# A change to a kernel

A Trainium2 kernel in raw Bass. Each change is traced through the code before it is run; then its result is given, and at the end why.

## The inputs

From the reference program:

~~~python
kernel_name = 'mk_recurrent_d2_jaxref_r8_5f2796'
~~~

The reference program's inputs, by name, type and shape:

~~~text
L0_attn_x: float32 [8, 512, 128]
L0_attn_down_w: float32 [128, 64]
L0_attn_down_b: float32 [64]
L0_attn_up_w: float32 [64, 128]
L0_attn_up_b: float32 [128]
L0_attn_norm1_w: float32 [64]
L0_attn_norm2_w: float32 [128]
L0_attn_qkv1_w: float32 [32, 96]
L0_attn_qkv1_b: float32 [96]
L0_attn_proj1_w: float32 [32, 32]
L0_attn_proj1_b: float32 [32]
L0_attn_rpb1: float32 [19, 8]
L0_attn_qkv2_w: float32 [32, 96]
L0_attn_qkv2_b: float32 [96]
L0_attn_proj2_w: float32 [32, 32]
L0_attn_proj2_b: float32 [32]
L0_attn_rpb2: float32 [39, 8]
L0_attn_ffn_w1: float32 [128, 256]
L0_attn_ffn_b1: float32 [256]
L0_attn_ffn_w2: float32 [256, 128]
L0_attn_ffn_b2: float32 [128]
L0_ffn_gate_w: float32 [8, 128]
L0_ffn_gate_b: float32 [8]
L0_ffn_w1: float32 [8, 256, 128]
L0_ffn_b1: float32 [8, 256]
L0_ffn_w3: float32 [8, 256, 128]
L0_ffn_b3: float32 [8, 256]
L0_ffn_w2: float32 [8, 128, 128]
L0_ffn_b2: float32 [8, 128]
L0_ffn_sw1: float32 [256, 128]
L0_ffn_sb1: float32 [256]
L0_ffn_sw3: float32 [256, 128]
L0_ffn_sb3: float32 [256]
L0_ffn_sw2: float32 [128, 128]
L0_ffn_sb2: float32 [128]
L1_attn_wq: float32 [128, 128]
L1_attn_wk: float32 [128, 128]
L1_attn_wv: float32 [128, 128]
L1_attn_wo: float32 [128, 128]
L1_attn_pope_bias: float32 [16, 8]
L1_ffn_ln_weight: float32 [128]
L1_ffn_router_w: float32 [128, 8]
L1_ffn_w1: float32 [8, 128, 352]
L1_ffn_w3: float32 [8, 128, 352]
L1_ffn_w2: float32 [8, 352, 128]
~~~

## The kernel

This version passes the check below. Parts that the changes do not touch are left out, as marked.

~~~python
from contextlib import ExitStack
import numpy as np
import concourse.bass as bass
from concourse import mybir
F32 = mybir.dt.float32
F32R = mybir.dt.float32r
I32 = mybir.dt.int32
ALU = mybir.AluOpType
ACT = mybir.ActivationFunctionType
AX = mybir.AxisListType
B, T, D = 8, 512, 128
NT = T // 128
TILES = B * NT
E = 8
WIN = (10, 20)
# ... lines 16 to 27 left out
BLK = 512
NBLK = (2 * B * T + E * (BLK - 1)) // BLK
SLOTS = NBLK * BLK
# ... lines 31 to 34 left out
FF = 352
FCH = [(0, 128), (128, 128), (256, 96)]
NCH = len(FCH)
PARTS = NBLK * NCH
V_W = H1 * (HD1 + 1) + 32 - (HD1 + 1)
SROWS = 48
UNITS = 2 * B
STEPS = 32
TAIL_AT = {1: 0, 3: 1, 5: 2, 7: 3, 9: 4, 11: 5, 13: 6}
PASS_AT = (2, 6, 12, 16)
LEAD = 20
def plan0():
# ... lines 47 to 56 left out
    for b in range(B + 1):
        for n in range(FRONT):
# ... lines 59 to 68 left out
            if b < B and n == 9:
                out.append(("split", b))
    while passed < PASSES + 3:
        out.append(("pass", passed))
# ... lines 73 to 138 stand in the diff
        if what == "norm":
            uses.append(("xnt", a[0]))
        elif what == "route":
            uses.append(("prefix",))
# ... lines 143 to 146 left out
    return {use: n for n, use in enumerate(uses)}
def turns1(plan):
    uses = []
    for what, *a in plan:
        if what == "norm":
# ... lines 152 to 173 stand in the diff
        "logits down gpair lpair y qkv S aux_full xit_tp "
        "logits1 h0_full h1_full ms st pv y1",
    "ScalarE":
        "init_a lexp qkv_sb wexp0 wexp1 h3g h3l th yev sqs0 xit split_hi gth "
        "lexp1 xrh sexp soft ex oe y1ev gth1",
    "GpSimd":
        "rstd rstd_xi rstd0 pstep wsub1 wpv1 rstd1 emb_k sl init_p",
    "VectorE":
        "init_v stats xn xi_raw xi_sq xi prod S_sb wmax0 wmax1 wsub0 wsum0 wsum1 wpv0 wout0 wout1 "
        "lsub hot eb pos gw gused lused gg lc a x1 h0 s_done split_lo gsum x0 step "
        "stats1 xn1 h lsub1 hot1 eb1 pos1 gw1 emb_q hi lo mx m2 fused ot gsum1 out",
    "the last reader of a shared bank":
        "aux_free h0_free h1_free",
# ... lines 187 to 193 stand in the diff
    with ctx:
        sem = {n: ctx.enter_context(nc.semaphore(n)) for n in " ".join(SIGNALS.values()).split()}
        def sb(name, shape, dt=F32, where=ctx):
            return where.enter_context(nc.sbuf_tensor(name, shape, dt))
        XS0D = nc.dram_tensor("XS0D", (SLOTS, D), F32, kind="Internal").ap()
        XS1D = nc.dram_tensor("XS1D", (SLOTS, D), F32, kind="Internal").ap()
        Y0D = nc.dram_tensor("Y0D", (SLOTS, D), F32, kind="Internal").ap()
        Y1D = nc.dram_tensor("Y1D", (SLOTS, D), F32, kind="Internal").ap()
        W1SD = nc.dram_tensor("W1SD", (E, 128, 4 * FF), F32, kind="Internal").ap()
        blocks = lambda d: d.rearrange("(j p t) d -> j p t d", p=128, t=NT)
        X = sb("X", [128, TILES, 128])
        XN = sb("XN", [128, TILES, 128])
        XNT = sb("XNT", [128, B, T])
        IDENT = sb("IDENT", [128, 128])
        ONES = sb("ONES", [128, 128])
# ... lines 209 to 212 left out
        LNW = sb("LNW", [128, 1])
        ROUTW = sb("ROUTW", [128, E])
        WATT = sb("WATT", [128, 6, 128])
        TRIG = sb("TRIG", [128, 4, T])
# ... lines 217 to 231 left out
        with ExitStack() as one:
# ... lines 233 to 244 left out
            ROWS = sb0("ROWS", [1, 3, 128])
            ALROW = sb0("ALROW", [1, 128])
            RPB = [sb0(f"RPB{r}", [128, 2 * WIN[r] - 1]) for r in range(2)]
            BIAS = [sb0(f"BIAS{r}", [128, WIN[r], WIN[r]]) for r in range(2)]
# ... lines 249 to 255 left out
            WB = sb0("WB", [128, 4, WB_W])
# ... lines 257 to 288 left out
        KS = sb1("KS", [128, 3, 4, T], F32R)
        V = sb1("V", [128, 2, NT, V_W])
        MAG = sb1("MAG", [128, 4, T])
        EH = sb1("EH", [128, 4, T])
# ... lines 293 to 299 left out
        A4 = sb1("A4", [128, 3, T])
        YE1 = sb1("YE1", [128, 2, NT, 128])
        XS1 = sb1("XS1", [128, 2, NT, 128])
        W2 = sb1("W2", [128, 2, NCH, 128])
# ... lines 304 to 307 left out
        XRH = sb1("XRH", [128, 2, T], F32R)
        XRL = sb1("XRL", [128, 2, T], F32R)
        WH = sb1("WH", [128, 2, 4, FF], F32R)
        TH1 = sb1("TH1", [128, 2, T])
        SL = sb1("SL", [128, 2, T])
        YGF = A4[:, 0:2, :].rearrange("p k (t d) -> p k t d", t=NT)
        PS = ctx.enter_context(nc.psum_tensor("PS", [128, 8, 512], F32))
        first, second = plan0(), plan1()
        AUX, SHARED = turns0(first), turns1(second)
# ... lines 317 to 320 left out
        def bc(ap, shape, axis):
            return ap.unsqueeze(axis).to_broadcast(shape)
# ... lines 323 to 325 left out
        def bank_filled(eng, *use):
            n = SHARED[use]
            eng.wait_ge(sem[f"h{n % 2}_full"], n // 2 + 1)
            return PS[:, 5 + n % 2, :], sem[f"h{n % 2}_free"]
        def layer0_over(eng):
            eng.wait_ge(sem["s_done"], B)
            eng.wait_ge(sem["yev"], PASSES)
# ... lines 333 to 338 left out
        def _(sp):
            x_t = A["x"].rearrange("(g p) d -> p g d", p=128)
            y_t = A["y"].rearrange("(b t p) d -> b p t d", b=B, t=NT)
            def load(dst, src, name):
                sp.dma_start(dst, src).then_inc(sem[name], 16)
# ... lines 344 to 367 left out
            sp.wait_ge(sem["init_p"], 1)
# ... lines 369 to 382 left out
            def passing(k):
                j = k - B + 2
                if 0 <= j < NBLK:
                    if j == 0:
                        sp.wait_ge(sem["eb"], 1)
                    if j >= 4:
                        sp.wait_ge(sem["y"], B + j - 4 + 1)
# ... lines 390 to 392 left out
                    if j == 0:
                        sp.wait_ge(sem["sent"], 16 * 2 * TILES)
                    if j >= 2:
                        sp.wait_ge(sem["aux_full"], AUX["xs", B + j - 2] + 1)
                    load(XS[:, j % 2], blocks(XS0D)[j], f"xs{j % 2}")
                j = k - B - 3
                if 0 <= j < NBLK:
                    sp.wait_ge(sem["yev"], B + j + 1)
                    load(blocks(Y0D)[j], YE[:, j % 2], f"sto{j % 2}")
            def split(e):
                sp.wait_ge(sem["split_lo"], e + 1)
# ... lines 404 to 411 left out
                elif what == "split":
                    split(*a)
# ... lines 414 to 421 stand in the diff
                    sp.wait_ge(sem[part], b + 1)
                    for dst, at, low in ((QS, 0, (0, 0, 1)), (KS, 2, (0, 1, 0))):
                        for r in range(3):
                            for par in range(2):
                                row = 64 * par + 16 * r
# ... lines 427 to 429 left out
            def turn(u):
                for part in range(2):
                    sp.wait_ge(sem["m2"], 2 * u + part + 1)
                    for par in range(2):
                        row = 64 * par + SROWS + part
                        at = 32 * (u % 2) + 4 * par
                        load(QS[row:row + 1, u % 3].bitcast(F32), M2[at:at + 4, part, :], f"mst{u % 3}")
            def weights(j):
                e = sp.value_load(EB[1][0:1, j:j + 1], min_val=0, max_val=E - 1)
                load(WH[:, j % 2].rearrange("p s f -> p (s f)").bitcast(F32),
# ... lines 440 to 473 stand in the diff
            sp.wait_ge(sem["stored"], 16 * B)
        @block.tensor
        def _(pe):
            def signal(ins, name):
                ins.then_inc(sem[name], 1)
# ... lines 479 to 488 left out
            def turned(out, src):
                for t in range(NT):
                    ins = pe.transpose(out[:, 128 * t:128 * t + 128], src[:, t, :], IDENT[:])
                return ins
# ... lines 493 to 496 left out
            def norm(b):
# ... lines 498 to 500 left out
            def down(b):
                pe.wait_ge(sem["aux_free"], AUX["xnt", b] + 1)
                signal(tok_matmul(tiles(LG[0], b), XNT[:, b], GATEW[:]), "logits")
# ... lines 504 to 526 left out
                        pe.wait_ge(sem["prod"], NCHUNK * b + c + 1)
# ... lines 528 to 533 left out
            def tail(b, k):
                if k == 0:
                    bank = aux("proj", b)
# ... lines 537 to 566 left out
            def passing(k):
                if k < PASSES:
# ... lines 569 to 575 left out
                    for pair, (used, full) in enumerate((("gused", "gpair"), ("lused", "lpair"))):
                        if k:
                            pe.wait_ge(sem[used], k)
                        for m in range(2):
                            at = 128 * (2 * pair + m)
                            ins = pe.matmul(PS[:, 2 * pair + m, :], w[:, at:at + 128], x, start=True, stop=True)
                        signal(ins, full)
                if B <= k + 1 < PASSES:
                    j = k + 1 - B
                    out = aux("xs", k + 1)
                    pe.wait_ge(sem[f"xs{j % 2}"], 16 * (j // 2 + 1))
                    signal(turned(out, XS[:, j % 2]), "aux_full")
                p = k - 2
                if 0 <= p < PASSES:
                    pe.wait_ge(sem["a"], p + 1)
                    if p:
                        pe.wait_ge(sem["yev"], p)
                    else:
                        pe.wait_ge(sem["lsub"], 1)
                    w, row = (WS0, ROWS[:, 2]) if p < B else (WB[:, (p - B) % 4], B2R[:, (p - B) % 4])
# ... lines 596 to 620 left out
            def bank(*use):
                n = SHARED[use]
                if n >= 2:
                    pe.wait_ge(sem[f"h{n % 2}_free"], n // 2)
                return PS[:, 5 + n % 2, :], f"h{n % 2}_full"
            def norm1(b):
                out, full = bank("xnt", b)
                pe.wait_ge(sem["xn1"], b + 1)
                signal(turned(out, X1N[:, b % 2]), full)
            def logits1(b):
# ... lines 631 to 641 stand in the diff
            def row_max(u, i):
                s = STEPS * u + i
                hp, t, par = i // 8, i // 2 % 4, i % 2
                if i == 0:
                    pe.wait_ge(sem[f"stk{u % 3}"], 16 * 12 * (u // 3 + 1))
# ... lines 647 to 651 left out
            def turn(u):
                out, full = bank("turn", u)
                pe.wait_ge(sem["mx"], STEPS * (u + 1))
# ... lines 655 to 657 left out
            def attend(m):
                u, n = divmod(m, 8)
                g, k = divmod(n, NT)
                pe.wait_ge(sem["ex"], 4 * m + 4)
                if n == 0:
                    filled = SHARED["v", u // 2]
                    pe.wait_ge(sem[f"h{filled % 2}_free"], filled // 2 + 1)
                if k == 0 and m:
                    pe.wait_ge(sem["oe"], 2 * u + g)
                for a in range(4):
                    at = (8 * (u % 2) + 4 * g + a) * (HD1 + 1)
                    ins = pe.matmul(PS[32 * a:32 * a + 32, 4, :], V[:, u // 2 % 2, k, at:at + 32], P[:, m % 2, a, :],
                                    start=k == 0, stop=k == NT - 1)
                signal(ins, "pv")
            def scores(u, i):
                n, half = divmod(i, 2)
                g, k = divmod(n, NT)
# ... lines 675 to 680 stand in the diff
                        pe.wait_ge(sem["ex"], s - 1)
                    rows = slice(64 * (a % 2), 64 * (a % 2) + SROWS + 2)
# ... lines 683 to 732 stand in the diff
                elif what == "logits":
                    logits1(*a)
                elif what == "route":
                    out, full = bank("prefix")
# ... lines 737 to 743 left out
                    row_max(*a)
                elif what == "turn":
# ... lines 746 to 753 stand in the diff
                    out, full = bank("ott", a[0])
                    pe.wait_ge(sem["ot"], 4 * a[0] + 4)
                    signal(turned(out, OT), full)
                elif what == "wo":
                    out, full = bank("wo", a[0])
# ... lines 759 to 766 stand in the diff
                act.activation(*a, **k).then_inc(sem[name], 1)
            def norm(b):
                go("aux_free", XNT[:, b], aux_filled(act, "xnt", b), ACT.Copy)
# ... lines 770 to 789 left out
            def tail(b, k):
# ... lines 791 to 799 left out
                if k in (4, 5):
                    c = k - 4
                    go("aux_free", GL[:, c, :], aux_filled(act, ("ffn1a", "ffn1b")[c], b), ACT.Gelu,
                       bias=FB1[:, c:c + 1])
            def passing(k):
                if k < PASSES:
                    bias = WS0[:, 512:516] if k < B else WB[:, (k - B) % 4, 512:516]
                    for s, (pair, used, done) in enumerate((("gpair", "gused", "h3g"), ("lpair", "lused", "h3l"))):
                        act.wait_ge(sem[pair], k + 1)
                        if k:
                            act.wait_ge(sem[used], k)
# ... lines 811 to 832 left out
            for what, *a in first:
# ... lines 834 to 848 left out
                elif what == "pass":
                    passing(*a)
# ... lines 851 to 875 stand in the diff
                    act.wait_ge(sem["init_p"], 4)
                if b >= 2:
                    act.wait_ge(sem["pv"], 16 * (b - 1))
                heads = V[:, b % 2, :, 0:H1 * (HD1 + 1)].rearrange("p t (h d) -> p t h d", h=H1)
                act.activation(heads[:, :, :, 0:HD1], src.rearrange("p (t h d) -> p t h d", t=NT, h=H1),
                               ACT.Copy).then_inc(free, 1)
            def scores(u, i):
                n, half = divmod(i, 2)
                m = 8 * u + n
                for a in range(2 * half, 2 * half + 2):
                    s = 4 * m + a
                    act.wait_ge(sem["st"], s + 1)
# ... lines 888 to 915 stand in the diff
                    act.wait_ge(sem["gsum"], b + 1)
                    if b:
                        act.wait_ge(sem["x0"], b)
                    go("gth", OTT[:], XNT[:, b], ACT.Tanh, scale=0.5)
                elif what == "norm":
                    src, free = bank_filled(act, "xnt", a[0])
                    act.activation(XNT[:, a[0]], src, ACT.Copy).then_inc(free, 1)
# ... lines 923 to 934 stand in the diff
                    grp = a[0]
                    act.wait_ge(sem["pv"], 4 * grp + 4)
                    if grp >= 2:
# ... lines 938 to 951 stand in the diff
                    if b:
                        act.wait_ge(sem["out"], b)
                    go("gth1", TH1[:, 0, :], A4[:, 2, :], ACT.Tanh, scale=0.5)
        @block.gpsimd
        def _(pool):
            done = {}
            def go(name, ins):
                done[name] = done.get(name, 0) + 1
                ins.then_inc(sem[name], 1)
                pool.wait_ge(sem[name], done[name])
            def rsqrt(dst, src, scale, eps, name):
                go("pstep", pool.tensor_scalar(VAR[:], src, scale, eps, ALU.mult, ALU.add))
# ... lines 964 to 989 left out
            for what, *a in first:
                if what == "stats":
                    b = a[0]
                    pool.wait_ge(sem["stats"], b + 1)
# ... lines 994 to 1010 left out
                elif what == "tail" and a[1] == 2:
                    pool.wait_ge(sem["sqs0"], a[0] + 1)
# ... lines 1013 to 1020 stand in the diff
                var = tiles(MV, b)[:, :, 1]
                for n, (k, c) in enumerate(((1.0, eps), (1.0 + eps, eps * eps))):
                    go("pstep", pool.tensor_scalar(VAR[:], var, k, c, ALU.mult, ALU.add))
# ... lines 1024 to 1030 left out
            for what, *a in second:
# ... lines 1032 to 1038 left out
                elif what == "route":
                    pool.wait_ge(sem["pos1"], 2)
                elif what == "send":
                    g = a[0]
                    for k in range(2):
# ... lines 1044 to 1065 stand in the diff
                        for n in range(2):
                            pool.wait_ge(sem[f"sto1_{n}"], 16 * len(range(n, NBLK, 2)))
                        pool.wait_ge(sem["y1"], PARTS)
# ... lines 1069 to 1072 left out
        def _(dve):
            count = [0]
            def go(name, ins):
                ins.then_inc(sem[name], 1)
            def step(ins):
                count[0] += 1
                ins.then_inc(sem["step"], 1)
                dve.wait_ge(sem["step"], count[0])
# ... lines 1081 to 1098 left out
            def route(L, RT, scale):
                s3 = [128, TILES, E]
                pre = ("", "1")[L]
                dve.wait_ge(sem["logits" + pre], B)
# ... lines 1103 to 1125 left out
                if L:
                    ps, free = bank_filled(dve, "prefix")
                    freed = SHARED["prefix",] // 2 + 1
                else:
                    ps, free = aux_filled(dve, "prefix"), sem["aux_free"]
# ... lines 1131 to 1166 left out
            def combine(b, yg, gw, dst, first_adds, name):
                for k in range(2):
                    for t in range(NT):
# ... lines 1170 to 1173 left out
                        else:
                            ins = dve.scalar_tensor_tensor(dst[:, t], yg[:, k, t], w, dst[:, t], ALU.mult, ALU.add)
# ... lines 1176 to 1224 left out
                        go("prod", dve.tensor_tensor(dst, bc(q, full, 3), bc(kk, full, 2), ALU.mult))
# ... lines 1226 to 1276 left out
                    dve.wait_ge(sem["th"], e + 1)
# ... lines 1278 to 1304 left out
            for what, *a in first:
# ... lines 1306 to 1312 left out
                elif what == "down":
# ... lines 1314 to 1316 left out
                    dve.wait_ge(sem["down"], b + 1)
                    go("xi_raw", dve.tensor_tensor(tiles(XIR, b), ntok(PS[:, 4 + b % 2, 0:256]),
                                                   bc(DOWNB[:], [128, NT, 64], 1), ALU.add))
                elif what == "route":
# ... lines 1321 to 1324 left out
                    dve.wait_ge(sem["init_p"], 3)
# ... lines 1326 to 1329 left out
                elif what == "pass":
                    passing(*a)
# ... lines 1332 to 1361 stand in the diff
                step(dve.scalar_tensor_tensor(g, g, 0.5, s, ALU.mult, ALU.mult))
                go("x0" if done == "gth" else "out", dve.tensor_tensor(tiles(X, b), tiles(X, b), g, ALU.add))
            for what, *a in second:
                if what == "sum":
# ... lines 1366 to 1373 left out
                elif what == "norm":
                    b = a[0]
                    dve.wait_ge(sem["rstd1"], 2 * b + 1)
                    if b >= 2:
                        n = SHARED["xnt", b - 2]
                        dve.wait_ge(sem[f"h{n % 2}_full"], n // 2 + 1)
# ... lines 1380 to 1389 left out
                elif what == "hilo":
                    b = a[0]
                    dve.wait_ge(sem["emb_q"], b + 1)
                    dve.wait_ge(sem["emb_k"], b + 1)
# ... lines 1394 to 1396 left out
                elif what == "max":
                    u, i = a
                    s = STEPS * u + i
                    hp, t, par = i // 8, i // 2 % 4, i % 2
                    dve.wait_ge(sem["ms"], s + 1)
                    if i == 0 and u >= 2:
                        n = SHARED["turn", u - 2]
# ... lines 1404 to 1410 stand in the diff
                        dve.wait_ge(sem[f"mst{(u - 2) % 3}"], 16 * 4 * ((u - 2) // 3 + 1))
                    m2 = M2[32 * (u % 2):32 * (u % 2) + 8]
                    go("m2", dve.tensor_scalar(m2[:, 0, :].bitcast(F32R), src[0:8], -1.0, None, ALU.mult))
                    dve.wait_ge(sem["m2"], 2 * u + 1)
                    dve.scalar_tensor_tensor(m2[:, 1, :].bitcast(F32R), src[0:8], -1.0, m2[:, 0, :],
                                             ALU.mult, ALU.subtract).then_inc(free, 1)
# ... lines 1417 to 1423 stand in the diff
                    den = DEN[:, grp % 2, :].rearrange("p (t a) -> p t a", t=NT)
                    if grp % 4 == 0 and grp:
                        n = SHARED["ott", grp // 4 - 1]
                        dve.wait_ge(sem[f"h{n % 2}_full"], n // 2 + 1)
                    step(dve.reciprocal(den, o[:, :, :, HD1]))
                    dst = OT[:].rearrange("p t (h d) -> p t h d", h=H1)[:, :, 4 * (grp % 4):4 * (grp % 4) + 4]
                    dve.tensor_tensor(dst, o[:, :, :, 0:HD1], bc(den, [128, NT, 4, HD1], 3), ALU.mult).then_inc(free, 1)
# ... lines 1431 to 1438 stand in the diff
                    if b:
                        dve.wait_ge(sem["out"], b)
                    n = SHARED["wo", b]
                    dve.wait_ge(sem[f"h{n % 2}_free"], n // 2 + 1)
# ... lines 1443 to 1445 left out
def kernel(**inputs):
# ... lines 1447 to 1475 left out
    count = np.concatenate([BLK * np.arange(E), np.arange(NBLK)]).astype(np.float32)
    arrays = {
# ... lines 1478 to 1480 left out
        "count": np.tile(count, (128, 1)),
# ... lines 1482 to 1499 left out
    ins, aps = {}, {}
# ... lines 1501 to 1507 left out
~~~

## The check

Each version is built for the chip and then run in the instruction-level simulator with its race detector on. The run must end, and the outputs must be finite and agree with the reference within bounds. A version can fail by a data race, a semaphore race, a deadlock, NaN or inf, wrong values, a read of memory that it has not written, or a refusal by the build. The simulator fills memory that was never written with NaN and refuses most reads of bytes that still belong to an earlier tile.

## Change 1, to the kernel above

~~~diff
--- before.py
+++ after.py
@@ -73,66 +73,106 @@
         passed += 1
     return out
 def plan1():
-    slots = [[] for _ in range(LEAD + 16 * UNITS + 14)]
+    count = LEAD + 16 * UNITS + 16
+    early, late = [[] for _ in range(count)], [[] for _ in range(count)]
     def put(slot, *item):
-        slots[slot].append(item)
+        early[slot].append(item)
+    def after(slot, *item):
+        late[slot].append(item)
     def chain(at, b):
-        put(at, "sum", b)
-        put(at, "get", b + 2) if b + 2 < B else None
-        put(at + 1, "mix", b)
-        put(at + 1, "stats", b)
-        put(at + 2, "norm", b)
-        put(at + 3, "logits", b)
+        after(at, "sum", b)
+        after(at + 1, "mix", b)
+        after(at + 1, "stats", b)
+        if b + 1 < B:
+            after(at + 1, "get", b + 1)
+        after(at + 2, "norm", b)
+        after(at + 3, "logits", b)
     def embed(at, b):
-        put(at, "qk", b, 1)
-        put(at + 1, "qk", b, 0)
-        put(at + 3, "mag", b, 1)
-        put(at + 4, "mag", b, 0)
-        put(at + 6, "hilo", b)
+        for n, par in enumerate((2, 3, 0, 1)):
+            put(at + n, "qk", b, par)
+            put(at + n + 1, "qkev", b, par)
+        put(at + 5, "exp", b)
+        put(at + 6, "ln", b)
+        put(at + 8, "mag", b)
+        put(at + 9, "hilo", b)
     for b in range(1, B):
-        chain(0 if b == 1 else 6 + 6 * (b - 2) + 6, b)
-    put(48, "route")
+        chain(1 if b == 1 else 8 + 6 * (b - 1), b)
+    put(54, "route")
     for g in range(TILES):
-        put(50 + g, "send", g)
-    embed(4, 1)
-    put(11, "stack", 2)
-    put(4, "v", 1)
+        put(56 + g, "send", g)
+    embed(6, 1)
+    put(5, "v", 1)
+    put(6, "vev", 1)
+    put(16, "stack", 2)
     for b in range(2, B):
         embed(32 * b - 21, b)
         put(32 * b - 8, "v", b)
+        put(32 * b - 7, "vev", b)
     for u in range(3, UNITS):
-        put(LEAD + 16 * (u - 2), "stack", u)
+        put(LEAD + 16 * (u - 2) + 2, "stack", u)
     for u in range(UNITS):
         put(16 * u + 16, "turn", u)
+        after(16 * u + 16, "minus", u)
         for g in range(2):
             at = LEAD + 16 * u + 10 + 8 * g
             put(at, "oe", 2 * u + g)
-            put(at + 1, "oq", 2 * u + g)
+            after(at, "oq", 2 * u + g)
+            after(at + 1, "ot", 2 * u + g)
             if u % 2 and g:
-                put(at + 3, "out", u // 2)
+                after(at + 2, "out", u // 2)
+                after(at + 3, "outev", u // 2)
                 put(at + 4, "wo", u // 2)
-    for n in range(PARTS + 5):
-        put(86 + 2 * n, "ff", n - 2)
+                put(at + 5, "woev", u // 2)
+    start = 92
+    for j in range(NBLK):
+        at = start + 2 * (NCH * j) - 2
+        put(at - 2 if j else at, "load", j)
+        after(at, "xs", j)
+        put(at + 1, "xrl", j)
+    for q in range(PARTS):
+        at = start + 2 * q
+        put(at, "h1", q)
+        after(at + 2, "h3", q)
+        after(at + 3, "prod", q)
+        put(at + 5, "down", q)
+        if q % NCH == NCH - 1:
+            put(at + 6, "yev", q // NCH)
     for b in range(B):
-        put(244 + 5 * b if b < B - 1 else len(slots) - 1, "get1", b)
-    out = [("get", 0), ("get", 1), ("sum", 0), ("get", 2), ("mix", 0), ("stats", 0), ("norm", 0), ("logits", 0),
-           ("qk", 0, 1), ("qk", 0, 0), ("v", 0), ("mag", 0, 1), ("mag", 0, 0), ("hilo", 0), ("stack", 0), ("stack", 1)]
-    for f, extra in enumerate(slots):
+        put(start + 2 * PARTS + 9 + 4 * b if b < B - 1 else count - 1, "get1", b)
+        if b < B - 1:
+            after(start + 2 * PARTS + 12 + 4 * b, "sum1", b)
+            put(start + 2 * PARTS + 13 + 4 * b, "mix1", b)
+    out = [("get", 0), ("sum", 0), ("mix", 0), ("stats", 0), ("get", 1), ("norm", 0), ("logits", 0)]
+    for n in (2, 3, 0, 1):
+        out += [("qk", 0, n), ("qkev", 0, n)]
+    out += [("exp", 0), ("ln", 0), ("v", 0), ("vev", 0), ("mag", 0), ("hilo", 0), ("stack", 0), ("stack", 1)]
+    for f in range(count):
         n = f - LEAD
+        if 2 * f < STEPS * UNITS:
+            out.append(("max", 2 * f // STEPS, 2 * f % STEPS))
         if 0 <= n < 16 * UNITS:
             out.append(("scores", n // 16, n % 16))
-        elif n == 16 * UNITS:
-            out.append(("lastpv",))
-        out += [("max", (2 * f + s) // STEPS, (2 * f + s) % STEPS) for s in range(2) if 2 * f + s < STEPS * UNITS]
-        out += extra
-    done = [b for what, *b in out if what == "get1"]
-    assert len(done) == B
-    final = []
-    for item in out:
-        final.append(item)
-        if item[0] == "get1" and item[1]:
-            final += [("sum1", item[1] - 1), ("mix1", item[1] - 1)]
-    return final + [("sum1", B - 1), ("mix1", B - 1)]
+        if n % 2 and 1 <= n // 2 <= 8 * UNITS:
+            out.append(("pv", n // 2 - 1))
+        out += early[f]
+        if 2 * f < STEPS * UNITS:
+            out.append(("max", (2 * f + 1) // STEPS, (2 * f + 1) % STEPS))
+        out += late[f]
+    return readers_first(out + [("sum1", B - 1), ("mix1", B - 1)])
+READER = {"qk": "qkev", "v": "vev", "turn": "minus", "oq": "ot", "out": "outev", "wo": "woev", "h3": "prod", "xs": "xrl"}
+def readers_first(plan):
+    out, held, moved = [], [], set()
+    for item in plan:
+        if item in moved:
+            continue
+        if item[0] in READER or item[0] in ("norm", "route", "h1"):
+            reader = (READER[item[0]], *item[1:]) if item[0] in READER else None
+            if len(held) > 1 and held[-2] not in out and held[-2] is not None:
+                out.append(held[-2])
+                moved.add(held[-2])
+            held.append(reader)
+        out.append(item)
+    return out
 def turns0(plan):
     uses = []
     for what, *a in plan:
@@ -152,22 +192,10 @@
             uses.append(("xnt", a[0]))
         elif what == "route":
             uses.append(("prefix",))
-        elif what == "qk":
-            uses += [("qk", a[0], 2 * a[1] + par) for par in range(2)]
-        elif what in ("v", "turn", "oq"):
-            uses.append((what, a[0]))
         elif what == "out":
             uses.append(("ott", a[0]))
-        elif what == "wo":
-            uses.append(("wo", a[0]))
-        elif what == "ff":
-            q = a[0]
-            if 0 <= q < PARTS:
-                uses.append(("h1", q))
-            if 0 <= q - 1 < PARTS:
-                uses.append(("h3", q - 1))
-            if (q + 2) % NCH == 0 and (q + 2) // NCH < NBLK:
-                uses.append(("xs", (q + 2) // NCH))
+        elif what in ("qk", "v", "turn", "oq", "wo", "h1", "h3", "xs"):
+            uses.append((what, *a))
     return {use: n for n, use in enumerate(uses)}
 SIGNALS = {
     "TensorE":
@@ -187,7 +215,7 @@
     "DMA":
         "x_in0 x_in1 x_in2 x_in3 w_a w_b w_c zero0 zero1 sent wb0 wb1 wb2 wb3 xs0 xs1 sto0 sto1 yg0 yg1 "
         "staged split_out sent1 wh0 wh1 xs1_0 xs1_1 sto1_0 sto1_1 ygf "
-        "stk0 stk1 stk2 mst0 mst1 mst2 stored",
+        "stk0 stk1 stk2 mst0 mst1 mst2 ones stored",
 }
 def build(nc, A):
     ctx = ExitStack()
@@ -414,8 +442,6 @@
             layer0_over(sp)
             def stack(u):
                 b, half = divmod(u, 2)
-                if u == 0:
-                    sp.wait_ge(sem["init_p"], 6)
                 if u >= 3:
                     sp.wait_ge(sem["pv"], 8 * (u - 2))
                 for part, src in (("hi", EH), ("lo", MAG)):
@@ -440,34 +466,33 @@
                      W1SD[bass.ds(e, 1)].rearrange("o p f -> p (o f)"), f"wh{j % 2}")
                 load(W2[:, j % 2].rearrange("p c d -> p (c d)"),
                      A["w2"][bass.ds(e, 1)].rearrange("o p f -> p (o f)"), f"wh{j % 2}")
-            def ff(q):
-                if q == -2:
+            def block_loads(j):
+                if j == 0:
                     sp.wait_ge(sem["eb1"], 1)
-                    weights(0)
+                if j >= 2:
+                    sp.wait_ge(sem["y1"], NCH * (j - 1))
+                weights(j)
+                if j == 0:
                     sp.wait_ge(sem["sent1"], 16 * 2 * TILES)
-                    load(XS1[:, 0], blocks(XS1D)[0], "xs1_0")
-                    load(XS1[:, 1], blocks(XS1D)[1], "xs1_1")
-                    weights(1)
-                j, c = divmod(q + 5, NCH)
-                if c == 0 and 2 <= j < NBLK:
+                if j >= 2:
                     n = SHARED["xs", j - 2]
                     sp.wait_ge(sem[f"h{n % 2}_full"], n // 2 + 1)
-                    load(XS1[:, j % 2], blocks(XS1D)[j], f"xs1_{j % 2}")
-                j, c = divmod(q + 2, NCH)
-                if c == 0 and 2 <= j < NBLK:
-                    sp.wait_ge(sem["y1"], NCH * (j - 1))
-                    weights(j)
-                j, c = divmod(q - 5, NCH)
-                if c == 0 and 0 <= j < NBLK:
-                    sp.wait_ge(sem["y1ev"], j + 1)
-                    load(blocks(Y1D)[j], YE1[:, j % 2], f"sto1_{j % 2}")
+                load(XS1[:, j % 2], blocks(XS1D)[j], f"xs1_{j % 2}")
+            for n in range(2):
+                row = 64 * n + SROWS
+                load(KS[row:row + 2].rearrange("p s h t -> p (s h t)").bitcast(F32).rearrange("p (c d) -> p c d", d=128),
+                     bc(ONES[0:2, :], [2, 12 * NT, 128], 1), "ones")
             for what, *a in second:
                 if what == "stack":
                     stack(*a)
-                elif what == "turn":
+                elif what == "minus":
                     turn(*a)
-                elif what == "ff":
-                    ff(*a)
+                elif what == "load":
+                    block_loads(*a)
+                elif what == "yev":
+                    j = a[0]
+                    sp.wait_ge(sem["y1ev"], j + 1)
+                    load(blocks(Y1D)[j], YE1[:, j % 2], f"sto1_{j % 2}")
                 elif what == "mix1":
                     sp.wait_ge(sem["out"], a[0] + 1)
                     load(y_t[a[0]], tiles(X, a[0]), "stored")
@@ -631,11 +656,9 @@
                 n = SHARED["xnt", b]
                 pe.wait_ge(sem[f"h{n % 2}_free"], n // 2 + 1)
                 signal(tok_matmul(tiles(LG[1], b), XNT[:, b], ROUTW[:]), "logits1")
-            def qk(b, which):
-                for par in range(2):
-                    n = 2 * which + par
-                    out, full = bank("qk", b, n)
-                    signal(pe.matmul(out, WATT[:, n, :], XNT[:, b], start=True, stop=True), full)
+            def qk(b, n):
+                out, full = bank("qk", b, n)
+                signal(pe.matmul(out, WATT[:, n, :], XNT[:, b], start=True, stop=True), full)
             def values(b):
                 out, full = bank("v", b)
                 signal(tok_matmul(ntok(out), XNT[:, b], WATT[:, 4, :]), full)
@@ -675,6 +698,8 @@
                 m = 8 * u + n
                 if i == 0:
                     pe.wait_ge(sem[f"mst{u % 3}"], 16 * 4 * (u // 3 + 1))
+                    if u == 0:
+                        pe.wait_ge(sem["ones"], 32)
                 for a in range(2 * half, 2 * half + 2):
                     s = 4 * m + a
                     if s >= 2:
@@ -683,50 +708,38 @@
                     hp = 2 * g + a // 2
                     signal(pe.matmul(PS[:, 2 + s % 2, :], KS[rows, u % 3, hp, 128 * k:128 * k + 128], QS[rows, u % 3, hp, :],
                                      start=True, stop=True), "st")
-                if half and m:
-                    attend(m - 1)
             def oq(grp):
                 out, full = bank("oq", grp)
                 pe.wait_ge(sem["oe"], grp + 1)
                 for t in range(NT):
                     ins = pe.transpose(out[:, 128 * t:128 * t + 128], OE[:, grp % 2, 128 * t:128 * t + 128], IDENT[:])
                 signal(ins, full)
-            def ff(q):
-                if 0 <= q < PARTS:
-                    j, c = divmod(q, NCH)
-                    f, m = FCH[c]
-                    out, full = bank("h1", q)
-                    if c == 0:
-                        pe.wait_ge(sem[f"wh{j % 2}"], 32 * (j // 2 + 1))
-                        n = SHARED["xs", j]
-                        pe.wait_ge(sem[f"h{n % 2}_free"], n // 2 + 1)
-                    for n, (w, x) in enumerate(((0, XRH), (0, XRL), (2, XRH))):
-                        ins = pe.matmul(out[0:m], WH[:, j % 2, w, f:f + m], x[:, j % 2, :], start=n == 0, stop=n == 2)
-                    signal(ins, full)
-                if 0 <= q - 1 < PARTS:
-                    j, c = divmod(q - 1, NCH)
-                    f, m = FCH[c]
-                    out, full = bank("h3", q - 1)
-                    for n, (w, x) in enumerate(((1, XRH), (1, XRL), (3, XRH))):
-                        ins = pe.matmul(out[0:m], WH[:, j % 2, w, f:f + m], x[:, j % 2, :], start=n == 0, stop=n == 2)
-                    signal(ins, full)
-                j, c = divmod(q + 2, NCH)
-                if c == 0 and j < NBLK:
-                    out, full = bank("xs", j)
-                    pe.wait_ge(sem[f"xs1_{j % 2}"], 16 * (j // 2 + 1))
-                    signal(turned(out, XS1[:, j % 2]), full)
-                if 0 <= q - 2 < PARTS:
-                    j, c = divmod(q - 2, NCH)
-                    m = FCH[c][1]
-                    pe.wait_ge(sem["fused"], q - 1)
-                    if c == 0:
-                        if j:
-                            pe.wait_ge(sem["y1ev"], j)
-                    for t in range(NT):
-                        ins = pe.matmul(PS[:, 7, 128 * t:128 * t + 128], A4[0:m, (q - 2) % 3, 128 * t:128 * t + 128],
-                                        W2[0:m, j % 2, c, :], start=c == 0 and t == 0,
-                                        stop=c == NCH - 1 and t == NT - 1, skip_group_check=True)
-                    signal(ins, "y1")
+            def hidden(which, q):
+                j, c = divmod(q, NCH)
+                f, m = FCH[c]
+                out, full = bank(("h1", "h3")[which], q)
+                if which == 0 and c == 0:
+                    pe.wait_ge(sem[f"wh{j % 2}"], 32 * (j // 2 + 1))
+                    n = SHARED["xs", j]
+                    pe.wait_ge(sem[f"h{n % 2}_free"], n // 2 + 1)
+                for n, (w, x) in enumerate(((which, XRH), (which, XRL), (2 + which, XRH))):
+                    ins = pe.matmul(out[0:m], WH[:, j % 2, w, f:f + m], x[:, j % 2, :], start=n == 0, stop=n == 2)
+                signal(ins, full)
+            def sorted_rows(j):
+                out, full = bank("xs", j)
+                pe.wait_ge(sem[f"xs1_{j % 2}"], 16 * (j // 2 + 1))
+                signal(turned(out, XS1[:, j % 2]), full)
+            def down1(q):
+                j, c = divmod(q, NCH)
+                m = FCH[c][1]
+                pe.wait_ge(sem["fused"], q + 1)
+                if c == 0 and j:
+                    pe.wait_ge(sem["y1ev"], j)
+                for t in range(NT):
+                    ins = pe.matmul(PS[:, 7, 128 * t:128 * t + 128], A4[0:m, q % 3, 128 * t:128 * t + 128],
+                                    W2[0:m, j % 2, c, :], start=c == 0 and t == 0,
+                                    stop=c == NCH - 1 and t == NT - 1, skip_group_check=True)
+                signal(ins, "y1")
             for what, *a in second:
                 if what == "norm":
                     norm1(*a)
@@ -746,8 +759,8 @@
                     turn(*a)
                 elif what == "scores":
                     scores(*a)
-                elif what == "lastpv":
-                    attend(8 * UNITS - 1)
+                elif what == "pv":
+                    attend(*a)
                 elif what == "oq":
                     oq(*a)
                 elif what == "out":
@@ -759,8 +772,14 @@
                     n = SHARED["ott", a[0]]
                     pe.wait_ge(sem[f"h{n % 2}_free"], n // 2 + 1)
                     signal(tok_matmul(ntok(out), OTT, WATT[:, 5, :]), full)
-                elif what == "ff":
-                    ff(*a)
+                elif what == "h1":
+                    hidden(0, *a)
+                elif what == "h3":
+                    hidden(1, *a)
+                elif what == "xs":
+                    sorted_rows(*a)
+                elif what == "down":
+                    down1(*a)
         @block.scalar
         def _(act):
             def go(name, *a, **k):
@@ -851,25 +870,24 @@
                 elif what == "split":
                     split(*a)
             layer0_over(act)
-            def qk(b, which):
-                if which and b:
-                    act.wait_ge(sem[f"stk{(2 * b - 2) % 3}"], 16 * 12 * ((2 * b - 2) // 3 + 1))
-                    act.wait_ge(sem[f"stk{(2 * b - 1) % 3}"], 16 * 12 * ((2 * b - 1) // 3 + 1))
-                for par in range(2):
-                    n = 2 * which + par
-                    src, free = bank_filled(act, "qk", b, n)
-                    act.activation(EH[:, n, :], src, ACT.Relu)
-                    ins = act.activation(MAG[:, n, :], src, ACT.Abs)
-                    ins.then_inc(free, 1)
-            def softplus(b, which):
-                at = slice(2 * which, 2 * which + 2)
-                n = SHARED["qk", b, 2 * which + 1]
-                act.wait_ge(sem[f"h{n % 2}_free"], n // 2 + 1)
-                n = SHARED["qk", b, 2 * which]
-                act.wait_ge(sem[f"h{n % 2}_free"], n // 2 + 1)
-                go("sexp", MAG[:, at], MAG[:, at], ACT.Exp, scale=-1.0)
-                act.wait_ge(sem["sexp"], 2 * b + 2 - which)
-                go("soft", MAG[:, at], MAG[:, at], ACT.Ln, bias=1.0)
+            def relu_abs(b, n):
+                if n == 2 and b:
+                    for u in (2 * b - 2, 2 * b - 1):
+                        act.wait_ge(sem[f"stk{u % 3}"], 16 * 12 * (u // 3 + 1))
+                src, free = bank_filled(act, "qk", b, n)
+                act.activation(EH[:, n, :], src, ACT.Relu)
+                act.activation(MAG[:, n, :], src, ACT.Abs).then_inc(free, 1)
+            def softplus(b, step):
+                for which in (1, 0):
+                    at = slice(2 * which, 2 * which + 2)
+                    if step == "exp":
+                        for n in (2 * which, 2 * which + 1):
+                            used = SHARED["qk", b, n]
+                            act.wait_ge(sem[f"h{used % 2}_free"], used // 2 + 1)
+                        go("sexp", MAG[:, at], MAG[:, at], ACT.Exp, scale=-1.0)
+                    else:
+                        act.wait_ge(sem["sexp"], 2 * b + 2 - which)
+                        go("soft", MAG[:, at], MAG[:, at], ACT.Ln, bias=1.0)
             def values(b):
                 src, free = bank_filled(act, "v", b)
                 if b == 0:
@@ -888,28 +906,25 @@
                     if m >= 2:
                         act.wait_ge(sem["pv"], m - 1)
                     go("ex", P[:, m % 2, a, :], PS[:, 2 + s % 2, :], ACT.Exp, scale=HD1 ** -0.5)
-            def ff(q):
-                if 0 <= q < PARTS:
-                    m = FCH[q % NCH][1]
-                    src, free = bank_filled(act, "h1", q)
-                    if q >= 2:
-                        act.wait_ge(sem["sl"], q - 1)
-                        act.wait_ge(sem["fused"], q - 1)
-                    act.activation(TH1[0:m, q % 2, :], src[0:m], ACT.Tanh, scale=0.5)
-                    act.activation(SL[0:m, q % 2, :], src[0:m], ACT.Copy).then_inc(free, 1)
-                j, c = divmod(q + 2, NCH)
-                if c == 0 and j < NBLK:
-                    src, _ = bank_filled(act, "xs", j)
-                    if j >= 2:
-                        n = SHARED["h3", NCH * (j - 1) - 1]
-                        act.wait_ge(sem[f"h{n % 2}_full"], n // 2 + 1)
-                    go("xrh", XRH[:, j % 2, :], src, ACT.Copy, scale=LNW[:, 0:1])
-                j, c = divmod(q - 4, NCH)
-                if c == 0 and 0 <= j < NBLK:
-                    act.wait_ge(sem["y1"], NCH * (j + 1))
-                    if j >= 2:
-                        act.wait_ge(sem[f"sto1_{j % 2}"], 16 * (j // 2))
-                    go("y1ev", YE1[:, j % 2].rearrange("p t d -> p (t d)"), PS[:, 7, :], ACT.Copy, scale=0.5)
+            def gate(q):
+                m = FCH[q % NCH][1]
+                src, free = bank_filled(act, "h1", q)
+                if q >= 2:
+                    act.wait_ge(sem["sl"], q - 1)
+                    act.wait_ge(sem["fused"], q - 1)
+                act.activation(TH1[0:m, q % 2, :], src[0:m], ACT.Tanh, scale=0.5)
+                act.activation(SL[0:m, q % 2, :], src[0:m], ACT.Copy).then_inc(free, 1)
+            def sorted_rows(j):
+                src, _ = bank_filled(act, "xs", j)
+                if j >= 2:
+                    n = SHARED["h3", NCH * (j - 1) - 1]
+                    act.wait_ge(sem[f"h{n % 2}_full"], n // 2 + 1)
+                go("xrh", XRH[:, j % 2, :], src, ACT.Copy, scale=LNW[:, 0:1])
+            def block_out(j):
+                act.wait_ge(sem["y1"], NCH * (j + 1))
+                if j >= 2:
+                    act.wait_ge(sem[f"sto1_{j % 2}"], 16 * (j // 2))
+                go("y1ev", YE1[:, j % 2].rearrange("p t d -> p (t d)"), PS[:, 7, :], ACT.Copy, scale=0.5)
             for what, *a in second:
                 if what == "sum":
                     b = a[0]
@@ -923,12 +938,12 @@
                 elif what == "route":
                     act.wait_ge(sem["lsub1"], 1)
                     go("lexp1", RT1[:, 1], RT1[:, 0], ACT.Exp)
-                elif what == "qk":
-                    qk(*a)
-                elif what == "v":
+                elif what == "qkev":
+                    relu_abs(*a)
+                elif what == "vev":
                     values(*a)
-                elif what == "mag":
-                    softplus(*a)
+                elif what in ("exp", "ln"):
+                    softplus(*a, what)
                 elif what == "scores":
                     scores(*a)
                 elif what == "oe":
@@ -938,14 +953,18 @@
                         n = SHARED["oq", grp - 2]
                         act.wait_ge(sem[f"h{n % 2}_full"], n // 2 + 1)
                     go("oe", OE[:, grp % 2, :], PS[:, 4, :], ACT.Copy)
-                elif what == "out":
+                elif what == "outev":
                     src, free = bank_filled(act, "ott", a[0])
                     act.activation(OTT[:], src, ACT.Copy).then_inc(free, 1)
-                elif what == "wo":
+                elif what == "woev":
                     src, free = bank_filled(act, "wo", a[0])
                     act.activation(XNT[:, a[0]], src, ACT.Copy).then_inc(free, 1)
-                elif what == "ff":
-                    ff(*a)
+                elif what == "h1":
+                    gate(*a)
+                elif what == "xs":
+                    sorted_rows(*a)
+                elif what == "yev":
+                    block_out(*a)
                 elif what == "sum1":
                     b = a[0]
                     act.wait_ge(sem["gsum1"], b + 1)
@@ -1013,8 +1032,6 @@
                     rsqrt(SCALES[:, 0, 0:NT], SQ[:, 1], 1.0 / 128, 1e-6, "rstd0")
             layer0_over(pool)
             go("init_p", pool.memset(V[:], 1.0))
-            for row in (32, 96):
-                go("init_p", pool.memset(KS[row:row + SROWS - 32 + 2].bitcast(F32), 1.0))
             def scales(b):
                 pool.wait_ge(sem["stats1"], b + 1)
                 eps = 1e-5
@@ -1044,22 +1061,20 @@
                         pool.indirect_dma_start(XS1D, bass.IndirectOffsetOnAxis(POS[1][:, k, g:g + 1], 0), XN[:, g, :],
                                                 None).then_inc(sem["sent1"], 16)
                 elif what == "mag":
-                    b, which = a
-                    if which:
-                        pool.wait_ge(sem["soft"], 2 * b + 1)
-                        mag, rel = MAG[:, 2:4], EH[:, 2:4]
-                        go("pstep", pool.tensor_tensor(mag, mag, rel, ALU.add))
-                        go("emb_k", pool.tensor_tensor(mag, mag, TRIG[:, 2:4], ALU.mult))
-                elif what == "ff":
+                    b = a[0]
+                    pool.wait_ge(sem["soft"], 2 * b + 1)
+                    mag, rel = MAG[:, 2:4], EH[:, 2:4]
+                    go("pstep", pool.tensor_tensor(mag, mag, rel, ALU.add))
+                    go("emb_k", pool.tensor_tensor(mag, mag, TRIG[:, 2:4], ALU.mult))
+                elif what == "h1":
                     q = a[0]
-                    if 0 <= q < PARTS:
-                        m = FCH[q % NCH][1]
-                        n = SHARED["h1", q]
-                        pool.wait_ge(sem[f"h{n % 2}_free"], n // 2 + 1)
-                        sl = SL[0:m, q % 2, :]
-                        th = TH1[0:m, q % 2, :]
-                        go("pstep", pool.tensor_tensor(th, th, sl, ALU.mult))
-                        go("sl", pool.tensor_tensor(sl, th, sl, ALU.add))
+                    m = FCH[q % NCH][1]
+                    n = SHARED["h1", q]
+                    pool.wait_ge(sem[f"h{n % 2}_free"], n // 2 + 1)
+                    sl = SL[0:m, q % 2, :]
+                    th = TH1[0:m, q % 2, :]
+                    go("pstep", pool.tensor_tensor(th, th, sl, ALU.mult))
+                    go("sl", pool.tensor_tensor(sl, th, sl, ALU.add))
                 elif what == "get1":
                     b = a[0]
                     if b == 0:
@@ -1332,30 +1347,26 @@
                 elif what == "split":
                     split(*a)
             layer0_over(dve)
-            def embed(b, which):
-                if which == 0:
-                    dve.wait_ge(sem["soft"], 2 * b + 2)
-                    mag, rel = MAG[:, 0:2], EH[:, 0:2]
-                    step(dve.tensor_tensor(mag, mag, rel, ALU.add))
-                    go("emb_q", dve.tensor_tensor(mag, mag, bc(TRIG[:, 0], [128, 2, T], 1), ALU.mult))
-            def ff(q):
-                if 0 <= q - 1 < PARTS:
-                    m = FCH[(q - 1) % NCH][1]
-                    src, free = bank_filled(dve, "h3", q - 1)
-                    dve.wait_ge(sem["sl"], q)
-                    if q - 1 >= 3:
-                        dve.wait_ge(sem["y1"], q - 3)
-                    dve.tensor_tensor(A4[0:m, (q - 1) % 3, :], src[0:m], SL[0:m, (q - 1) % 2, :], ALU.mult
-                                      ).then_inc(free, 1)
-                    n = SHARED["h3", q - 1]
-                    dve.wait_ge(free, n // 2 + 1)
-                    dve.sem_inc(sem["fused"], 1)
-                j, c = divmod(q + 2, NCH)
-                if c == 0 and j < NBLK:
-                    src, free = bank_filled(dve, "xs", j)
-                    dve.wait_ge(sem["xrh"], j + 1)
-                    dve.scalar_tensor_tensor(XRL[:, j % 2, :], src, LNW[:, 0:1], XRH[:, j % 2, :].bitcast(F32),
-                                             ALU.mult, ALU.subtract).then_inc(free, 1)
+            def embed(b):
+                dve.wait_ge(sem["soft"], 2 * b + 2)
+                mag, rel = MAG[:, 0:2], EH[:, 0:2]
+                step(dve.tensor_tensor(mag, mag, rel, ALU.add))
+                go("emb_q", dve.tensor_tensor(mag, mag, bc(TRIG[:, 0], [128, 2, T], 1), ALU.mult))
+            def prod(q):
+                m = FCH[q % NCH][1]
+                src, free = bank_filled(dve, "h3", q)
+                dve.wait_ge(sem["sl"], q + 1)
+                if q >= 3:
+                    dve.wait_ge(sem["y1"], q - 2)
+                dve.tensor_tensor(A4[0:m, q % 3, :], src[0:m], SL[0:m, q % 2, :], ALU.mult).then_inc(free, 1)
+                n = SHARED["h3", q]
+                dve.wait_ge(free, n // 2 + 1)
+                dve.sem_inc(sem["fused"], 1)
+            def sorted_rest(j):
+                src, free = bank_filled(dve, "xs", j)
+                dve.wait_ge(sem["xrh"], j + 1)
+                dve.scalar_tensor_tensor(XRL[:, j % 2, :], src, LNW[:, 0:1], XRH[:, j % 2, :].bitcast(F32),
+                                         ALU.mult, ALU.subtract).then_inc(free, 1)
             def mix(b, g, th, s, done):
                 dve.wait_ge(sem[done], b + 1)
                 step(dve.scalar_tensor_tensor(g, ntok(th), 1.0, g, ALU.add, ALU.mult))
@@ -1404,7 +1415,7 @@
                         dve.wait_ge(sem[f"h{n % 2}_full"], n // 2 + 1)
                     go("mx", dve.tensor_reduce(MX[:, u % 2, t, 4 * par + hp:4 * par + hp + 1], PS[:, s % 2, :], AX.X,
                                                ALU.max))
-                elif what == "turn":
+                elif what == "minus":
                     u = a[0]
                     src, free = bank_filled(dve, "turn", u)
                     if u >= 2:
@@ -1417,7 +1428,7 @@
                     n = SHARED["turn", u]
                     dve.wait_ge(free, n // 2 + 1)
                     dve.sem_inc(sem["m2"], 1)
-                elif what == "oq":
+                elif what == "ot":
                     grp = a[0]
                     src, free = bank_filled(dve, "oq", grp)
                     o = src.rearrange("p (t a r) -> p t a r", t=NT, a=4)
@@ -1431,8 +1442,10 @@
                     n = SHARED["oq", grp]
                     dve.wait_ge(free, n // 2 + 1)
                     dve.sem_inc(sem["ot"], 1)
-                elif what == "ff":
-                    ff(*a)
+                elif what == "prod":
+                    prod(*a)
+                elif what == "xrl":
+                    sorted_rest(*a)
                 elif what == "sum1":
                     b = a[0]
                     dve.wait_ge(sem["ygf"], 16 * 8 * (b + 1))
~~~

### Trace

1. Hunks in order.
 - `plan1`: split into `early`/`late` slots; fills and reads of the shared banks become separate items (`qk`/`qkev`, `v`/`vev`, `turn`/`minus`, `oq`/`ot`, `out`/`outev`, `wo`/`woev`, `h3`/`prod`, `xs`/`xrl`). `ff` is cut into `load`, `xs`, `xrl`, `h1`, `h3`, `prod`, `down`, `yev`. `readers_first` is new.
 - `turns1`: numbers uses by item (PSUM banks 5 and 6).
 - `SIGNALS`: adds `ones`.
 - SP: drops `init_p >= 6`, adds two DMAs into `KS` rows 48-49 and 112-113, replaces `ff` by `block_loads`/`yev`.
 - PE: `qk` per matrix, wait on `ones`, `pv` apart from `scores`, `hidden`, `sorted_rows`, `down1`.
 - ScalarE: `relu_abs`, `softplus` by step, `gate`, `block_out`.
 - GpSimd: two `KS` memsets gone; `mag` loses its `which`, `ff` becomes `h1`.
 - VectorE: `embed`, `prod`, `sorted_rest`, `minus`, `ot`.

2. Who writes the `KS` ones now? `scores` reads `rows = slice(64 * (a % 2), 64 * (a % 2) + SROWS + 2)`, so rows 0-49 and 64-113. `stack` writes `64 * par + 16 * r`, r up to 2: rows 0-47 and 64-111. The rest are rows 48, 49, 112, 113, and `row = 64 * n + SROWS` with `KS[row:row + 2]` gives exactly those. Each row has 3*4*512 = 6144 elements; the source is [2, 48, 128] = 6144 per row. Shapes agree. The old memset covered from row 32 because of its start partition; that surplus was overwritten by `stack`, hence the old wait. Dropping `init_p >= 6` leaves no overlap. The step-0 dimension is on the source; the Trainium skill's DMA page allows a source to repeat, and forbids repeats only in a destination.

3. Is that write ordered with readers and with the region's earlier use? Each DMA adds 16; PE does `pe.wait_ge(sem["ones"], 32)` at u = 0, i = 0, so both have landed fully. Later units follow on the same PE queue. The writes stand after `layer0_over(sp)`, which waits for `s_done` and `yev`; its remaining lines are left out, as are the lines filling `ONES`. `row_max` body is also left out, but it ran before `QS` rows 48-49 existed for that unit, since those come from `turn` after the maxima. Among the remaining `init_p` waiters, `act.wait_ge(sem["init_p"], 4)` still matches the `V` memset as the fourth increment.

4. Can the shared ring deadlock? PE fill n waits `h{n % 2}_free >= n // 2`, the read of use n-2. In `readers_first`, before a fill is appended, `held` has n entries and `held[-2]` is use n-2; a reader not yet out is put in first. `norm`, `route`, `h1` carry None because fill and read are one item. All eleven fill kinds of `turns1` (`norm`, `route`, `qk`, `v`, `turn`, `oq`, `out`, `wo`, `h1`, `h3`, `xs`) are recognised. So each free precedes, in plan order, the fill that needs it. A moved reader is skipped later through `moved`, so counts stay single.

5. Can a moved reader outrun its own needs? `prod q` at earliest follows `h3 q` (slot 92+2q+2); it needs `sl >= q+1` (from `h1 q`, slot 92+2q) and `y1 >= q-2` (`down q-3`, slot 92+2q-1). Both earlier. `vev b` from slot 32b-8 needs `pv >= 16(b-1)`; pv m runs at slot 20+2m+3, so m = 16(b-1)-1 is at 32b-11. Earlier. `qkev(b, 2)` needs stacks 2b-2 and 2b-1; stack 2b-1 is at 20+16(2b-3)+2 = 32b-26, `qk` at 32b-21. For b = 1 both stacks stand in the head. `minus`, `ot`, `outev`, `woev` need their fill and older DMAs or fills. `xrl` needs `xrh`, issued at `xs`. No inversion.

6. Attention, by slot. Group grp ends with pv at 20+8grp+9; `oe` is early at +10; the next group's first pv at +11 waits `oe`. `ex` for m waits `pv >= m-1`; pv m-2 is at n = 2m-1, before scores at n = 2m. The last pv is n = 257, slot 277 of 292. `turn u` at 16u+16 waits 32(u+1) maxima; the last is in slot 16u+15. `stack u` waits `pv >= 8(u-2)`; that pv is at 20+16(u-2)+1, the stack one slot later. Reads of `KS[u % 3]` by unit u-3 are over by then.

7. Does `load j` look ahead on SP? It stands at slot 92+6j-4 and waits `y1 >= 3(j-1)`, the `down` of q = 3j-4 at slot 92+6j-3. So SP waits for an item one slot later. Does anything before that `down` need a later SP item? The late part of the load's slot may hold `minus`, whose `mst` is needed by `scores` four slots on; slot 89+6j is odd, while scores with i = 0 and `row_max` with i = 0 fall in even slots. `xs j` is at 92+6j-2 late, after the `down`, and `h1` at 92+6j. No cycle. For j = 0 the load is at slot 90, with `eb1` from slot 54 and sends ending at slot 87.

8. Block pipeline reuse. Are `XRH`/`XRL` overwritten too soon? `xs j` on ScalarE waits the `h3` full of q = 3(j-1)-1, at slot 92+6j-6; PE finishes matmuls in order, and `XRL` follows through `xrh`. `XS1` waits the `xs j-2` full; `WH`, `W2` wait `y1`. `A4[q % 3]` waits `y1 >= q-2`; `SL` waits `fused >= q-1`. `yev j` at 92+6j+10 follows `down 3j+2` at +9, and `down` of block j+1 at +11 waits `y1ev >= j+1`. `wh` gains 32 per block, as waited.

9. Embedding. `exp` runs which = 1 then 0, so `sexp` reaches 2b+1 and 2b+2, which is `2 * b + 2 - which`. The waits `soft >= 2b+1` for keys and 2b+2 for queries match. `stack 2b` at 32b-10 follows `hilo b` at 32b-12.

10. Tail. `get1 b` at 239+4b, `sum1 b` at 242+4b late, `mix1 b` at 243+4b ahead of `get1 b+1`. `wo 6` ends near slot 251, `sum1 6` is at 266; `woev 7` at 283 precedes `get1 7` at 291. Seven pairs plus the last give eight. The pool waits inside `get` and `get1` are left out; issuing each gather later relative to the sums only relaxes them.

11. `OTT` is scratch for `gth` until `mix 7` (slot 45) and rewritten by `outev 0` (slot 57); that needs `ott`, then `ot` on VectorE after the mix. Closed.

12. No certain fault was found. Riskiest new access: the DMA of ones into `KS`, closed toward PE by `pe.wait_ge(sem["ones"], 32)` and toward layer 0 by `layer0_over(sp)`, part of which is left out. The next risk is the look-ahead of `load`, closed in step 7. The forecast is a pass, with a race or deadlock through unprinted lines as the residue.

Verdict before the run: it passes the check (chance of passing: 80 in 100).

### Result

The version passed the check. It also gave the right result on a Trainium2 chip.

## Why change 1 passed

A near version deadlocked:

~~~text
DeadlockException: Deadlock detected!
simulate(): machine quiescent with 11 timeline(s) still parked — deadlock:
  Core 0: PE waits for ACT, ACT waits for PE.
  Core 0: PE is stuck at I-3756 (EventSemaphore, just before kernel.py:701): h0_free (Sem198) is 12 and must be >= 13. ACT I-8666 (Activation, kernel.py:865) would add 1, but comes 5 instructions after I-8659, where ACT is stuck; 124 more instructions would add to it.
  Core 0: ACT is stuck at I-8659 (EventSemaphore, just before kernel.py:772): st (Sem113) is 54 and must be >= 55. PE I-3764 (Matmult, kernel.py:695) would add 1, but comes 6 instructions after I-3756, where PE is stuck; 457 more instructions would add to it.
[cut]
~~~

From that version to this one:

~~~diff
--- before.py
+++ after.py
@@ -159,5 +159,19 @@
             out.append(("max", (2 * f + 1) // STEPS, (2 * f + 1) % STEPS))
         out += late[f]
-    return out + [("sum1", B - 1), ("mix1", B - 1)]
+    return readers_first(out + [("sum1", B - 1), ("mix1", B - 1)])
+READER = {"qk": "qkev", "v": "vev", "turn": "minus", "oq": "ot", "out": "outev", "wo": "woev", "h3": "prod", "xs": "xrl"}
+def readers_first(plan):
+    out, held, moved = [], [], set()
+    for item in plan:
+        if item in moved:
+            continue
+        if item[0] in READER or item[0] in ("norm", "route", "h1"):
+            reader = (READER[item[0]], *item[1:]) if item[0] in READER else None
+            if len(held) > 1 and held[-2] not in out and held[-2] is not None:
+                out.append(held[-2])
+                moved.add(held[-2])
+            held.append(reader)
+        out.append(item)
+    return out
 def turns0(plan):
     uses = []
~~~

Banks 5 and 6 alternate over the numbered uses, and PE's `bank` makes use n wait for the read of use n-2. That rule is in the code: `pe.wait_ge(sem[f"h{n % 2}_free"], n // 2)`. Every engine walks one plan, so a fill placed before the read it needs can close a cycle.

The near version returned the plan unsorted and met this. Counting uses in its order, `qk` (2, 1) in slot 46 is use 24, `norm` 7 is 25 and `oq` 2, late in slot 46, is 26. Use 26 needs `h0_free` >= 13, the message's number. The missing increment is `qkev` (2, 1), placed early in slot 47, after that slot's `scores`. ScalarE stops in those scores at `st` >= 55 (s = 54, slot 20 + 27 = 47), and PE would issue that matmul only after `oq` 2. The message names the semaphores and engines; the pair `oq` 2 and `qkev` (2, 1) is likely, from the recount.

Here `readers_first` meets `oq` 2 with 26 entries in `held`; `held[-2]` is use 24, not yet in `out`, so `out.append(held[-2])` puts `qkev` (2, 1) ahead of the fill, and `moved` drops its later copy. ScalarE then reads the bank before the slot 47 scores, and PE goes on.

The trace in hindsight. The forecast was right. Step 4 decided it: `held[-2]` is use n-2 and its reader is placed before the fill, the very thing the near version lacked. It argued generally and did not find the first place (`oq` 2 against `qkev` (2, 1)) where the order would otherwise break.

Step 9 is false for b = 1: "`stack 2b` at 32b-10 follows `hilo b` at 32b-12". There `hilo` 1 is in slot 15 and `stack` 2 in slot 16; the formula holds for b >= 2, and the order holds in both cases.

Step 3 rested on left-out lines for layer 0 and `row_max`, step 10 for the pool waits (though the waits of `get1` on `sto1_` and `y1` for b = 0 are printed). The pass settles those doubts for the simulator's run; the chip run gave the right result.

To carry over. When fills and reads of a two-bank ring become separate items of one plan that all engines walk, number the uses and check that the read of use n-2 precedes fill n in the plan, including where fills of different pipelines meet in one slot.
